# A change to a kernel

A Trainium2 kernel in raw Bass. Each change is traced through the code before it is run; then its result is given, and at the end why.

## The inputs

The reference program's inputs, by name, type and shape:

~~~text
L0_attn_x: float32 [4, 1024, 256]
L0_attn_w_attn: float32 [256, 768]
L0_attn_w_proj: float32 [256, 256]
L0_ffn_wqkv: float32 [2, 256, 1536]
L0_ffn_q_scale: float32 [2, 64]
L0_ffn_k_scale: float32 [2, 64]
L0_ffn_wo: float32 [2, 512, 256]
L0_ffn_ln_g: float32 [2, 256]
L0_ffn_ln_b: float32 [2, 256]
L0_ffn_w1: float32 [2, 256, 1364]
L0_ffn_b1: float32 [2, 1364]
L0_ffn_w2: float32 [2, 682, 256]
L0_ffn_b2: float32 [2, 256]
L1_attn_Wq: float32 [256, 256]
L1_attn_bq: float32 [256]
L1_attn_Wk: float32 [256, 256]
L1_attn_bk: float32 [256]
L1_attn_Wv: float32 [256, 256]
L1_attn_bv: float32 [256]
L1_attn_Wu: float32 [256, 256]
L1_attn_bu: float32 [256]
L1_attn_Wo: float32 [256, 256]
L1_attn_bo: float32 [256]
L1_attn_ln_w: float32 [256]
L1_attn_ln_b: float32 [256]
L1_ffn_W1: float32 [1024, 256]
L1_ffn_b1: float32 [1024]
L1_ffn_W2: float32 [256, 1024]
L1_ffn_b2: float32 [256]
~~~

## The kernel

This version passes the check below. Parts that the changes do not touch are left out, as marked.

~~~python
from contextlib import ExitStack
import numpy as np
import concourse.bass as bass
from concourse import mybir
F32 = mybir.dt.float32
F32R = mybir.dt.float32r
BF16 = mybir.dt.bfloat16
ALU = mybir.AluOpType
ACT = mybir.ActivationFunctionType
AX = mybir.AxisListType
P = 128
B, N, D = 4, 1024, 256
TB = N // P
NT = B * TB
KD = D // P
DEPTH = 2
NRUN = 2 * DEPTH
HEADS, DH = 8, 64
INNER = HEADS * DH
KI = INNER // P
HID = D * 4 * 2 // 3
CH = -(-HID // P)
HTAIL = HID - (CH - 1) * P
TAILG = 64
U = 4
NIT = NT // U
GRP = NIT
# ... lines 28 to 32 left out
CF = FF // P
# ... lines 34 to 36 left out
ATTN = {
    "pe": """sc0+0 pt3-1 k+2 pv2-1 sc1+0 pv3-1 sc2+0 pt0+0 v+2 pt1+0 ot-1 ht+3 qT+1 sc3+0 pv0+0 wo-1 kT+1
             pv1+0 pt2+0 q+3""",
    "dv": """norm_k+1 wo-2 q+2 sum_q+2 rs-1 sc1+0 on-1 k+2 sc2+0 sum_k+2 ot-1 qT+1 sc3+0 ht+3 kT+1 norm_q+2
             sc0+1""",
    "ac": """sc3-1 kT+0 pt2-1 pt3-1 q+2 k+2 sc0+0 sc1+0 pt0+0 v+2 ot-1 qT+1 ht+3 sc2+0 pt1+0""",
    "pl": "add_q+1 add_k+1 sum_k+1",
    "sp": "wo-2 ld+4",
# ... lines 45 to 54 stand in the diff
        self.h = handle
    def inc(self, ins, n=1):
        ins.then_inc(self.h, n)
    def wait(self, e, n):
        e.wait_ge(self.h, n + OFF)
    def wait_alone(self, e, n, passed):
        e.wait_ge(self.h, n + OFF)
        e.sem_inc(passed, 1)
# ... lines 63 to 94 left out
def build(nc, a, out):
    ctx = ExitStack()
    with ctx:
        scope = [ctx]
        def sb(name, shape, dt=F32):
            return scope[-1].enter_context(nc.sbuf_tensor(name, shape, dt))
        def ev(name):
            return Ev(ctx.enter_context(nc.semaphore(name)))
        ya = nc.dram_tensor("ya", (B * (N + 1), P), F32, kind="Internal").ap()
        yb = nc.dram_tensor("yb", (B * (N + 1), P), F32, kind="Internal").ap()
        x_v = a["L0_attn_x"].rearrange("b (t p) c -> p (b t) c", p=P)
        out_v = out.rearrange("b (t p) c -> p (b t) c", p=P)
        bank = [ctx.enter_context(nc.psum_tensor(f"bank{i}", [P, 512], F32)) for i in range(8)]
        X = sb("X", [P, NT, D])
        Y = sb("Y", [P, NT, D])
        raw = sb("raw", [P, 3072])
# ... lines 111 to 120 left out
        mhalf = sb("mhalf", [P, 16])
        eps = sb("eps", [P, TB])
        zrow = sb("zrow", [B, P])
        rotc = sb("rotc", [P, 4, TB, DH])
        scales = sb("scales", [P, 2 * DH])
# ... lines 126 to 131 stand in the diff
        scope.append(ExitStack())
        wq_h, wq_l = sb("wqkv_hi", [P, KD, 3 * INNER], F32R), sb("wqkv_lo", [P, KD, 3 * INNER], F32R)
        wo_h, wo_l = sb("wo_hi", [P, KI, D], F32R), sb("wo_lo", [P, KI, D], F32R)
        rot = sb("rot", [P, 4, TB, DH])
# ... lines 136 to 140 left out
        qk = [sb(f"qk{i}", [P, 2 * INNER]) for i in range(2)]
# ... lines 142 to 145 left out
        V = [sb(f"V{i}", [P, INNER]) for i in range(U)]
# ... lines 147 to 155 left out
        w1_h, w1_l = sb("w1_hi", [P, KD, (2 * CH - 1) * P], F32R), sb("w1_lo", [P, KD, (2 * CH - 1) * P], F32R)
        w2_h, w2_l = sb("w2_hi", [P, CF, D], F32R), sb("w2_lo", [P, CF, D], F32R)
        HB = sb("HB", [P, U, D])
        Xn = sb("Xn", [P, U, D])
        gTh, gTl = sb("gT_hi", [P, KD, 512], F32R), sb("gT_lo", [P, KD, 512], F32R)
# ... lines 161 to 169 stand in the diff
        wa = raw[:, 0:KD * 3 * D].rearrange("p (k n) -> p k n", k=KD)
        wp = raw[:, KD * 3 * D:KD * 4 * D].rearrange("p (k n) -> p k n", k=KD)
        Xn0 = [sb(f"lnx{i}", [P, D]) for i in range(2)]
        st0, mv0, rv0 = sb("st0", [P, 2, 6]), sb("mv0", [P, 2, 2]), sb("rv0", [P, 2])
# ... lines 174 to 184 left out
        dl = sb("delta", [P, 4, 4 * VA])
# ... lines 186 to 206 left out
        us = [sb(f"u{i}", [P, D]) for i in range(2)]
        o1 = [sb(f"o1_{i}", [P, D]) for i in range(2)]
        y1 = [sb(f"y1_{i}", [P, D]) for i in range(2)]
        yT1 = [sb(f"y1T{i}", [P, D]) for i in range(2)]
# ... lines 211 to 217 stand in the diff
        s_st = [ev(f"s_st{i}") for i in range(U)]
        s_stb = ev("s_stb")
        s_x = ev("s_x")
# ... lines 221 to 227 stand in the diff
                      + s_ld + s_st + list(s.values()) + list(s_ln.values()) + list(z.values()) + list(g.values()))
        everything = [x for x in everything if x is not s_init]
        block = ctx.enter_context(nc.Block())
        def program(E, e):
            pe, ac, dv, pl, sp = E == "pe", E == "ac", E == "dv", E == "pl", E == "sp"
            prep = {"raw": 0, "raw2": 0, "small": 0, "A": 0, "B": 0, "V": 0, "P": 0}
            def loop(n, body):
                with e.Fori(0, n) as i:
                    body(i)
            def flat(ap):
                return ap.rearrange("p a c -> p (a c)")
            def tile(buf, T):
                return flat(buf[:, bass.ds(T, 1), :])
# ... lines 241 to 249 left out
            def loaded(which):
                {"raw": s_raw, "raw2": s_raw2, "small": s_small}[which].wait(e, prep[which])
            def dve(f):
                if dv:
                    s_prepV.inc(f())
                prep["V"] += 1
            def act(f):
                if ac:
                    s_prepA.inc(f())
                prep["A"] += 1
# ... lines 260 to 263 left out
            def tens(f):
                if pe:
                    s_prepP.inc(f())
                prep["P"] += 1
            def sync(who, *on):
                if who == E:
                    for x in on:
                        {"V": s_prepV, "A": s_prepA, "B": s_prepB, "P": s_prepP}[x].wait(e, prep[x])
# ... lines 272 to 283 left out
            dve(lambda: e.memset(mhalf[:, :], -0.5))
            dve(lambda: e.memset(eps[:, :], 1e-5))
            dve(lambda: e.memset(zrow[:, :], 0.0))
            for who in ("sp", "pe", "ac", "pl", "dv"):
                sync(who, "V")
            if sp:
                for y in (ya, yb):
                    s_small.inc(e.dma_start(y.rearrange("(b n) c -> b n c", b=B)[:, 0, :], zrow[:, :]), 16)
# ... lines 292 to 333 stand in the diff
                     a["L0_ffn_wqkv"][one, :, :].rearrange("a (k p) n -> p (a k) n", p=P), "raw")
                load(raw2[:, 0:KI * D].rearrange("p (k n) -> p k n", k=KI),
                     a["L0_ffn_wo"][one, :, :].rearrange("a (k p) n -> p (a k) n", p=P), "raw2")
                for i, name in enumerate(("L0_ffn_q_scale", "L0_ffn_k_scale")):
                    load(scales[:, i * DH:(i + 1) * DH], a[name][one, :].to_broadcast([P, DH]), "small")
            def prep_A():
                if not sp:
                    loaded("raw")
                    loaded("raw2")
# ... lines 343 to 345 left out
                for j in range(2):
                    sc_ = scales[:, j * DH:(j + 1) * DH]
                    c_, s_ = rot[:, 2 * j, :, :], rot[:, 2 * j + 1, :, :]
                    c0, s0 = rotc[:, 2 * j, :, :], rotc[:, 2 * j + 1, :, :]
# ... lines 350 to 394 left out
            def attn_steps(run):
                R0 = NT * run
                def ld(T, u):
                    if sp:
                        s["peHT"].wait(e, R0 + T - (U - 1))
                        row = P * T + (T // TB)
                        s_ld[u].inc(e.dma_start(H[u][:, 0:P], tile(Y, T)[:, 0:P]), 16)
                        s_ld[u].inc(e.dma_start(H[u][:, P:D], ya[bass.ds(row, P), :]), 16)
                def ht(T, u):
# ... lines 404 to 508 left out
                def sc_(T, u, gi):
# ... lines 510 to 514 left out
                    if pe:
                        s["dvKT"].wait(e, 2 * G + 2)
                        s["acEX"].wait(e, n - 1)
                        if u == 0:
                            s["plM0"].wait(e, GRP * run + T // U + 1)
# ... lines 520 to 534 left out
                    if ac:
                        s["dvMX"].wait(e, n + 1)
                        s["pePT"].wait(e, n - 1)
                        for i, h in enumerate(hs):
                            ins = e.activation(Pb[gi % 2][:, i * 256:(i + 1) * 256], bk[:, i * 256:(i + 1) * 256], ACT.Exp,
                                               bias=nm[r][:, 2 * gi + i:2 * gi + i + 1], accum_out=sums[r][:, h:h + 1])
# ... lines 541 to 581 left out
                def ot_(T, u):
                    G = R0 + T
                    if pe:
                        s["dvON"].wait(e, G + 1)
                        s["dvY"].wait(e, G)
# ... lines 587 to 595 left out
                def wo_(T, u):
# ... lines 597 to 605 left out
                        s["dvY"].inc(e.tensor_tensor(tile(Y, T), bank[7][:, 0:D], tile(Y, T), ALU.add))
                    if sp:
                        s["dvY"].wait(e, G + 1)
                        row = P * T + (T // TB) + 1
# ... lines 610 to 617 left out
            def pass_A(run):
                def mask_of(it):
                    s["peS"].wait(e, NG * (NT * run + U * it - U) + NG)
# ... lines 621 to 630 left out
                s["dvY"].wait(e, NT * (run + 1))
                if sp:
                    for x in s_st:
                        x.wait(e, 16 * GRP * (run + 1))
            def loads_B(l):
                one = bass.ds(l, 1)
                W1 = raw[:, 0:KD * 2 * HID].rearrange("p (k n) -> p k n", k=KD)
                load(W1, a["L0_ffn_w1"][one, :, :].rearrange("a (k p) n -> p (a k) n", p=P), "raw")
                W2 = raw2[:, 0:CH * D].rearrange("p (k n) -> p k n", k=CH)
                load(W2[:, 0:CH - 1, :], a["L0_ffn_w2"][one, 0:(CH - 1) * P, :].rearrange("a (k p) n -> p (a k) n", p=P), "raw2")
                load(W2[0:HTAIL, CH - 1, :], a["L0_ffn_w2"][one, (CH - 1) * P:HID, :].rearrange("a p n -> (a p) n"), "raw2")
                load(vec[:, 0:KD], a["L0_ffn_ln_g"][one, :].rearrange("a (k p) -> p (a k)", p=P), "small", True)
                load(vec[:, 4:4 + KD], a["L0_ffn_ln_b"][one, :].rearrange("a (k p) -> p (a k)", p=P), "small", True)
                b1 = a["L0_ffn_b1"]
                for j in range(2):
                    load(bias1[:, j * CH:j * CH + CH - 1],
                         b1[one, j * HID:j * HID + (CH - 1) * P].rearrange("a (k p) -> p (a k)", p=P), "small", True)
                    r0 = TAILG * j
# ... lines 649 to 701 stand in the diff
                tens(lambda: e.matmul(bank[0][:, 0:1], ones[:, :], thr[:, 0:1], start=True, stop=True))
                sync("dv", "P")
                dve(lambda: e.tensor_scalar(thr[:, 1:2], bank[0][:, 0:1], 1.0 / (FF * D), 1e-5, ALU.mult, ALU.add))
                sync("dv", "V")
                dve(lambda: e.tensor_scalar(thr[:, 2:3], thr[:, 1:2], 0.5, None, ALU.mult))
                dve(lambda: e.tensor_scalar(thr[:, 3:4], thr[:, 1:2], -0.5, None, ALU.mult))
                sync("dv", "V")
                neg = Y[:, 0:TB, :].rearrange("p t c -> p (t c)")
# ... lines 710 to 713 left out
            def loads_F():
                load(raw[:, 0:CF * D].rearrange("p (c n) -> p c n", c=CF), a["L1_ffn_W1"].rearrange("(c p) n -> p c n", p=P), "raw")
                load(raw2[:, :].rearrange("p (c n) -> p c n", c=KD), a["L1_ffn_W2"].rearrange("(c p) n -> p c n", p=P), "raw2")
            def prep_F():
# ... lines 718 to 731 left out
                for k in range(KD):
                    for c in range(CF):
                        tens(lambda: e.transpose(bank[4 + c // 2][:, (2 * (c % 2) + k) * P:(2 * (c % 2) + k + 1) * P],
                                                 Wb[:, k * FF + c * P:k * FF + (c + 1) * P], identf))
                sync("dv", "P")
                for c in range(CF):
                    src = bank[c // 2][:, 2 * (c % 2) * P:2 * (c % 2) * P + D]
                    dve(lambda: e.tensor_copy(w1_h[:, :, c * P:(c + 1) * P], src.rearrange("p (k f) -> p k f", k=KD)))
                    src2 = bank[4 + c // 2][:, 2 * (c % 2) * P:2 * (c % 2) * P + D]
                    dve(lambda: e.tensor_copy(w2_h[:, c, :], src2))
# ... lines 742 to 748 stand in the diff
                def loadh(n):
                    if sp and l0:
                        s["dvXN"].wait(e, U * (G0 + n))
                        T = U * n
                        s["sHB"].inc(e.dma_start(HB[:, :, 0:P], Y[:, bass.ds(T, U), 0:P]), 16)
                        src = yb[bass.ds(P * T + n // 2, U * P), :].rearrange("(u p) c -> p u c", p=P)
                        s["sHB"].inc(e.dma_start(HB[:, :, P:D], src), 16)
                def hb(n):
                    s["sHB"].wait(e, 32 * (G0 + n + 1))
                def src(n, u):
                    return HB[:, u, :] if l0 else tile(X, U * n + u)
                def ln1(n):
                    G = G0 + n
                    if dv:
# ... lines 763 to 767 left out
                        s["dvST"].wait_alone(e, G + 1, s_passed)
# ... lines 769 to 771 left out
                    if pl:
                        s["dvAG"].wait(e, G + 1)
                        s["plRV"].inc(e.tensor_tensor(rv[:, :], mv[:, :, 1], eps[:, 0:U], ALU.add))
                        s["plRV"].wait(e, 2 * G + 1)
                        s["plRV"].inc(e.tensor_tensor(rv[:, :], rv[:, :], mhalf[:, 0:U], ALU.pow))
                def ln2(n):
                    G = G0 + n
                    if dv:
                        s["plRV"].wait(e, 2 * G + 2)
                        s["peTR"].wait(e, 2 * G)
                        for u in range(U):
                            s["dvXN"].inc(e.tensor_scalar(Xn[:, u, :], src(n, u), mv[:, u, 0:1], rv[:, u:u + 1],
                                                          ALU.subtract, ALU.mult))
                    if pl:
                        if l0:
                            hb(n)
                        else:
                            s["dvXN"].wait(e, U * G + U)
                        v = R[:, bass.ds(U * n, U), :]
                        s["plB2"].inc(e.tensor_tensor(v, v, brow[:, :].unsqueeze(1).to_broadcast([P, U, D]), ALU.add))
                def tr(n):
                    G = G0 + n
                    if pe:
                        s["dvXN"].wait(e, U * G + U)
                        s["dvLO"].wait(e, 2 * G)
                        for k in range(KD):
                            for u in range(U):
                                i = e.transpose(bank[k][:, u * P:(u + 1) * P], Xn[:, u, k * P:(k + 1) * P], identf)
                            s["peTR"].inc(i)
# ... lines 801 to 810 stand in the diff
                        if l0:
                            i = three(o, w1_h[w], w1_l[w], gTh[:, k, :], gTl[:, k, :], k == 0, k == KD - 1)
                        else:
                            e.matmul(o, w1_h[w], gTh[:, k, :], start=(k == 0), stop=False)
                            i = e.matmul(o, w1_h[w], gTl[:, k, :], start=False, stop=(k == KD - 1))
                    return i
                def piece(n, c):
                    ci = cb + nch * n + c
# ... lines 819 to 821 left out
                    tail = l0 and c == CH - 1
                    m = HTAIL if tail else P
                    gp = slice(TAILG, TAILG + HTAIL) if tail else slice(0, P)
                    if pe:
                        if c == 0:
                            s["dvLO"].wait(e, 2 * G + 2)
                        s["dvHD" if l0 else "acU"].wait(e, ci - 1)
# ... lines 829 to 834 left out
                    if l0:
                        if ac:
                            s["peG"].wait(e, ci + 1)
                            s["dvHD"].wait(e, ci - 1)
                            s["acU"].inc(e.activation(gate[p2][0:m, :], bg[gp, :], ACT.Gelu, bias=bias1[gp, CH + c:CH + c + 1]))
                        if dv:
                            s["acU"].wait(e, ci + 1)
                            if not tail:
                                s["peA"].wait(e, (CH - 1) * G + c + 1)
                            s["dvHD"].inc(e.scalar_tensor_tensor(hid[p2][0:m, :], (bg if tail else ba)[0:m, :],
                                                                 bias1[0:m, c:c + 1], gate[p2][0:m, :], ALU.add, ALU.mult))
                            s["dvHD"].wait(e, ci + 1)
                            s["peW2"].wait(e, U * G)
                            s["xxHH"].inc(e.tensor_copy(hidh[0:m, c, :], hid[p2][0:m, :]))
                    else:
                        if ac:
                            s["peG"].wait(e, ci + 1)
                            s["dvHL"].wait(e, ci - 1)
                            s["acU"].inc(e.activation(hid[p2][:, :], bg[:, :], ACT.Relu, bias=bias1[:, c:c + 1]))
                            s["acU"].wait(e, ci + 1)
                            s["peW2"].wait(e, U * G)
                            s["xxHH"].inc(e.activation(hidh[:, c, :], hid[p2][:, :], ACT.Copy))
                    if dv:
                        s["xxHH"].wait(e, ci + 1)
                        if not l0:
                            s["peW2"].wait(e, U * G)
                        s["dvHL"].inc(e.tensor_tensor(hidl[0:m, c, :], hid[p2][0:m, :], hidh[0:m, c, :].bitcast(F32), ALU.subtract))
                def w2_(n):
                    G = G0 + n
                    for u in range(U):
                        i_ = U * G + u
                        o = bank[6 + u % 2][:, 0:D]
                        if pe:
                            s["dvYB"].wait(e, i_ - 1)
                            for c in range(nch):
                                m = HTAIL if (l0 and c == CH - 1) else P
                                if u == 0:
                                    s["dvHL"].wait(e, cb + nch * n + c + 1)
# ... lines 873 to 880 left out
                        if dv:
                            s["peW2"].wait(e, i_ + 1)
                            if u == 0:
                                s["plB2"].wait(e, G + 1)
                            v = tile(R, U * n + u)
                            if l0:
                                s["dvYB"].inc(e.tensor_tensor(v, o, v, ALU.add))
                            else:
                                s["dvYB"].inc(e.scalar_tensor_tensor(v, o, 0.5, v, ALU.mult, ALU.add))
                    if sp and (l0 or final):
                        s["dvYB"].wait(e, U * G + U)
# ... lines 892 to 897 left out
                def group(n, last):
                    if not last:
                        loadh(n + 1)
                    for c in range(nch):
                        piece(n, c)
                        if c == 1 and not last:
                            ln1(n + 1)
                        if c == 3 and not last:
                            ln2(n + 1)
                    if not last:
                        tr(n + 1)
# ... lines 909 to 916 stand in the diff
                s["dvYB"].wait(e, U * (G0 + GRP))
                if (sp or dv) and l0:
                    s_stb.wait(e, 16 * (G0 + GRP))
                if sp and final:
                    s_stb.wait(e, 16 * GRP * (NRUN + 1))
            def merge(c):
                if dv:
                    def body(n):
                        v, w = X[:, bass.ds(U * n, U), :], Y[:, bass.ds(U * n, U), :]
                        s["mdvY"].inc(e.scalar_tensor_tensor(flat(v), flat(w), 0.5, flat(v), ALU.mult, ALU.add))
                    loop(GRP, body)
                s["mdvY"].wait(e, GRP * (c + 1))
            def loads_lin():
                load(wa, a["L0_attn_w_attn"].rearrange("(k p) n -> p k n", p=P), "raw")
                load(wp, a["L0_attn_w_proj"].rearrange("(k p) n -> p k n", p=P), "raw")
            def linear_attention():
                if not sp:
                    loaded("raw")
                act(lambda: e.activation(flat(wa_h[:, :, :]), flat(wa), ACT.Copy))
                act(lambda: e.activation(flat(wp_h[:, :, :]), flat(wp), ACT.Copy))
                for i in range(2):
                    pool(lambda: e.memset(qkp[i][:, :, :, :], 0.0))
                    pool(lambda: e.memset(va[i][:, :, :], 1.0))
                pool(lambda: e.memset(Sbd[:, :, :], 0.0))
# ... lines 941 to 948 stand in the diff
                    r = u % 2
                    if dv:
                        z["dvST"].inc(e.bn_stats(st0[:, r, :], tile(X, T)))
                        z["dvST"].wait_alone(e, T + 1, s_passed)
                        z["dvAG"].inc(e.bn_aggr(mv0[:, r, :], st0[:, r, :]))
                    if pl:
                        z["dvAG"].wait(e, T + 1)
                        z["plRV"].inc(e.tensor_tensor(rv0[:, r:r + 1], mv0[:, r, 1:2], eps[:, 0:1], ALU.add))
                        z["plRV"].wait(e, 2 * T + 1)
                        z["plRV"].inc(e.tensor_tensor(rv0[:, r:r + 1], rv0[:, r:r + 1], mhalf[:, 0:1], ALU.pow))
                def ln2(T, u):
                    r = u % 2
                    if dv:
                        z["plRV"].wait(e, 2 * T + 2)
                        z["peTR"].wait(e, T - 1)
                        z["dvXN"].inc(e.tensor_scalar(Xn0[r][:, :], tile(X, T), mv0[:, r, 0:1], rv0[:, r:r + 1],
                                                      ALU.subtract, ALU.mult))
                def ht(T, u):
                    r = u % 2
                    if pe:
                        z["dvXN"].wait(e, T + 1)
                        z["dvDL"].wait(e, T - 1)
# ... lines 971 to 973 left out
                    if ac:
                        z["peTR"].wait(e, T + 1)
# ... lines 976 to 984 left out
                def qk(T, u):
# ... lines 986 to 998 left out
                def feat(T, u):
                    r = u % 2
                    if dv:
                        z["acEX"].wait(e, T + 1)
                        z["peDL"].wait(e, T - 1)
# ... lines 1004 to 1008 left out
                def v(T, u):
                    r = u % 2
                    if pe:
                        z["dvHT"].wait(e, T + 1)
                        z["dvX"].wait(e, T - 1)
                        z["peV"].inc(proj(bank[2][:, 0:D], h0h[r], h0l[r], wa_h, wa_l, 2 * D, D))
                    if ac:
                        z["peV"].wait(e, T + 1)
                        z["peNU"].wait(e, T - 1)
                        z["acV"].inc(e.activation(va[r][:, :, 0:D0], bank[2][:, 0:D].rearrange("p (h d) -> p h d", h=H0),
                                                  ACT.Copy))
                def tq(T, u, j):
                    r = u % 2
                    if pe:
                        z["dvQK"].wait(e, T + 1)
                        z["dvAT"].wait(e, 4 * (T - 1) + j + 1)
# ... lines 1025 to 1031 left out
                def sc(T, u, g_):
                    r = u % 2
                    if pe:
                        z["acTQ"].wait(e, 2 * T + 2)
                        z["dvAT"].wait(e, 4 * (T - 1) + g_ + 1)
# ... lines 1037 to 1041 left out
                    if dv:
                        z["peAT"].wait(e, 4 * T + g_ + 1)
                        z["peNU"].wait(e, T)
                        z["dvAT"].inc(e.tensor_tensor(
                            at[g_][:, :, :], bank[4 + g_][:, :].rearrange("p (c k) -> p c k", c=4),
                            causal.unsqueeze(1).to_broadcast([P, 4, P]), ALU.mult))
                def delta(T, u):
                    r = u % 2
                    if pe:
                        z["acV"].wait(e, T + 1)
                        z["dvQK"].wait(e, T + 1)
                        z["dvTY"].wait(e, T)
# ... lines 1054 to 1058 left out
                    if dv:
                        z["peDL"].wait(e, T + 1)
                        z["dvSB"].wait(e, T)
                        keep = misc[:, bass.ds(T + MK, 1)]
                        z["dvDL"].inc(e.scalar_tensor_tensor(
                            dl[:, :, :], bank[0][:, 0:4 * 4 * VA].rearrange("p (c x) -> p c x", c=4), keep,
                            blk.unsqueeze(1).to_broadcast([P, 4, 4 * VA]), ALU.mult, ALU.mult))
                def num(T, u):
                    r = u % 2
                    if pe:
                        z["dvSB"].wait(e, T)
                        z["dvAT"].wait(e, 4 * T + 4)
                        z["acV"].wait(e, T + 1)
                        z["dvY"].wait(e, T)
# ... lines 1073 to 1079 left out
                    if dv:
                        z["peNU"].wait(e, T + 1)
                        z["dvDL"].wait(e, T + 1)
                        keep = misc[:, bass.ds(T + MK, 1)]
                        z["dvSB"].inc(e.scalar_tensor_tensor(flat(Sbd[:, :, :]), flat(Sbd[:, :, :]), keep, flat(dl[:, :, :]),
                                                             ALU.mult, ALU.add))
                        x = bank[3][:, 0:H0 * VA].rearrange("p (h d) -> p h d", h=H0)
                        z["dvDN"].inc(e.tensor_scalar(dn[:, :], x[:, :, D0], 1e-6, None, ALU.add))
                        z["dvDN"].wait(e, T + 1)
                        z["dvRC"].inc(e.reciprocal(rc[:, :], dn[:, :]))
                        z["dvRC"].wait(e, T + 1)
                        z["peTY"].wait(e, T)
                        z["dvY"].inc(e.tensor_tensor(y0[:, :].rearrange("p (h d) -> p h d", h=H0), x[:, :, 0:D0],
                                                     rc[:, :].unsqueeze(2).to_broadcast([P, H0, D0]), ALU.mult))
                def ty(T, u):
                    if pe:
                        z["dvY"].wait(e, T + 1)
# ... lines 1097 to 1100 left out
                    if ac:
                        z["peTY"].wait(e, T + 1)
                        z["pePR"].wait(e, T)
                        z["acTY"].inc(e.activation(yTh[:, :], bank[0][:, 0:D], ACT.Copy))
                    if dv:
                        z["acTY"].wait(e, T + 1)
                        z["dvTY"].inc(e.tensor_tensor(yTl[:, :], bank[0][:, 0:D], yTh[:, :].bitcast(F32), ALU.subtract))
                def pr(T, u):
                    if pe:
                        z["dvTY"].wait(e, T + 1)
                        z["acV"].wait(e, before(T + 1) + 1)
                        z["pePR"].inc(proj(bank[2][:, 0:D], yTh, yTl, wp_h, wp_l, 0, D))
# ... lines 1113 to 1124 stand in the diff
                def row(name):
                    return a[name].rearrange("(a n) -> a n", a=1).to_broadcast([P, D])
                load(wkv[:, :, 0:D], w("L1_attn_Wk"), "raw")
                load(wkv[:, :, D:2 * D], w("L1_attn_Wv"), "raw")
                for dst, name in ((wqg, "L1_attn_Wq"), (wug, "L1_attn_Wu"), (wog, "L1_attn_Wo")):
                    load(dst, w(name), "raw")
                for dst, name in ((bkv[:, 0:D], "bk"), (bkv[:, D:2 * D], "bv"), (burow, "bu"), (lnw, "ln_w"), (lnb, "ln_b"),
                                  (borow, "bo")):
                    load(dst, row("L1_attn_" + name), "raw2")
                load(vec[:, 0:KD], a["L1_attn_bq"].rearrange("(k p) -> p k", p=P), "small", True)
            def gated_attention():
# ... lines 1136 to 1141 left out
                def ln1(b):
                    if dv:
# ... lines 1144 to 1146 left out
                        g["dvST"].wait_alone(e, b + 1, s_passed)
# ... lines 1148 to 1150 left out
                    if pl:
                        g["dvAG"].wait(e, b + 1)
                        g["plRV"].inc(e.tensor_tensor(rv1[:, :], mv1[:, :, 1], eps[:, 0:TB], ALU.add))
                        g["plRV"].wait(e, 2 * b + 1)
                        g["plRV"].inc(e.tensor_tensor(rv1[:, :], rv1[:, :], mhalf[:, 0:TB], ALU.pow))
                def ln2(b, t):
                    T = TB * b + t
                    if dv:
                        g["plRV"].wait(e, 2 * b + 2)
                        g["peTR"].wait(e, T - 1)
                        g["dvXN"].inc(e.tensor_scalar(Xn1[t % 2][:, :], tile(X, T), mv1[:, t, 0:1], rv1[:, t:t + 1],
                                                      ALU.subtract, ALU.mult))
                def tr(b, t):
                    T = TB * b + t
                    if pe:
                        g["dvXN"].wait(e, T + 1)
                        g["acHT"].wait(e, T)
                        g["acTY"].wait(e, TB * b)
# ... lines 1169 to 1171 left out
                    if ac:
                        g["peTR"].wait(e, T + 1)
                        g["acHT"].inc(e.activation(h1[:, :, t * P:(t + 1) * P],
                                                   bank[0][:, 0:D].rearrange("p (k x) -> p k x", k=KD), ACT.Copy))
                def kv(b, t):
                    T = TB * b + t
                    o = bank[1 + t % 2]
                    if pe:
                        g["acHT"].wait(e, T + 1)
                        g["dvKV"].wait(e, T - 1)
                        g["dvX"].wait(e, TB * b)
# ... lines 1183 to 1238 left out
                def bo(b):
                    if pl:
                        g["dvXN"].wait(e, TB * b + TB)
# ... lines 1242 to 1261 left out
                def ln3(b):
                    if dv:
                        g["dvS2"].wait_alone(e, TB * b + TB, s_passed)
# ... lines 1265 to 1272 left out
                def u_(b, t):
# ... lines 1274 to 1282 left out
                    if dv:
                        g["plR2"].wait(e, 2 * b + 2)
                        g["acO"].wait(e, TB * b + t + 1)
                        g["dvY"].wait(e, T - 1)
# ... lines 1287 to 1295 left out
                def y_(b, t):
                    T = TB * b + t
                    r = t % 2
                    if dv:
                        g["plO"].wait(e, 2 * T + 2)
                        g["dvU"].wait(e, T + 1)
                        g["peTY"].wait(e, T - 1)
                        g["dvY"].inc(e.tensor_tensor(y1[r][:, :], us[r][:, :], o1[r][:, :], ALU.mult))
                    if pe:
                        g["dvY"].wait(e, T + 1)
                        g["acHT"].wait(e, TB * b + TB)
                        g["acTY"].wait(e, T)
# ... lines 1308 to 1310 left out
                    if ac:
                        g["peTY"].wait(e, T + 1)
                        g["pePR"].wait(e, T - 1)
                        g["acTY"].inc(e.activation(yT1[r][:, :], bank[0][:, 0:D], ACT.Copy))
                def pr(b, t):
# ... lines 1316 to 1318 left out
                    if pe:
                        g["acTY"].wait(e, T + 1)
                        g["dvKV"].wait(e, TB * b + TB)
                        g["dvX"].wait(e, T - 1)
# ... lines 1323 to 1325 left out
                    if dv:
                        g["pePR"].wait(e, T + 1)
                        g["plBO"].wait(e, b + 1)
                        g["dvX"].inc(e.tensor_tensor(tile(X, T), o, tile(X, T), ALU.add))
                def batch(b, last):
# ... lines 1331 to 1348 left out
                    for t in range(TB + 2):
# ... lines 1350 to 1353 left out
                        if t >= 2:
                            pr(b, t - 2)
                ln1(0)
                loop(B - 1, lambda b: batch(b, False))
# ... lines 1358 to 1382 stand in the diff
            gated_attention()
            ffn(NRUN + 1, CH * GRP * NRUN + CF * GRP, False, True)
        @block.tensor
        def _(e):
            program("pe", e)
        @block.scalar
        def _(e):
            program("ac", e)
# ... lines 1391 to 1414 left out
~~~

## The check

Each version is built for the chip and then run in the instruction-level simulator with its race detector on. The run must end, and the outputs must be finite and agree with the reference within bounds. A version can fail by a data race, a semaphore race, a deadlock, NaN or inf, wrong values, a read of memory that it has not written, or a refusal by the build. The simulator fills memory that was never written with NaN and refuses most reads of bytes that still belong to an earlier tile.

## Change 1, to the kernel above

~~~diff
--- before.py
+++ after.py
@@ -45,10 +45,10 @@
 }
 LINEAR = {
     "pe": "sc3+0 delta+0 pr-1 qT+1 kT+1 ht+2 num+0 qk+2 sc0+1 ty+0 sc1+1 v+1 sc2+1",
-    "dv": "ln1+3 ty-1 sc2+0 feat+1 sc3+0 delta+0 ln2+3 ht+2 num+0 pr-1 qk+2 sc0+1 sc1+1",
+    "dv": "ln1+3 ty-1 sc2+0 feat+1 sc3+0 delta+0 ln2+3 ht+2 num+0 pr-1 y_norm-2 qk+2 sc0+1 sc1+1 y_stats-1",
     "ac": "v+0 qk+1 qT+1 ht+2 kT+1 ty+0",
-    "pl": "ln1+3",
-    "sp": "",
+    "pl": "ln1+3 y_stats-1",
+    "sp": "y_norm-2",
 }
 class Ev:
     def __init__(self, handle):
@@ -126,6 +126,10 @@
         brow = sb("brow", [P, D])
         vec = sb("vec", [P, 32])
         bias1 = sb("bias1", [P, 2 * CH + 4])
+        stats = [sb(f"stats{i}", [P, U, 6]) for i in range(2)]
+        meanvar = [sb(f"meanvar{i}", [P, U, 2]) for i in range(2)]
+        rstd = [sb(f"rstd{i}", [P, U]) for i in range(2)]
+        st, mv, rv = stats[0], meanvar[0], rstd[0]
         s_init = ev("init")
         s_raw, s_raw2, s_small = ev("raw"), ev("raw2"), ev("small")
         s_prepA, s_prepB, s_prepV, s_prepP = ev("prepA"), ev("prepB"), ev("prepV"), ev("prepP")
@@ -161,9 +165,7 @@
         gate = [sb(f"gate{i}", [P, 512]) for i in range(2)]
         hid = [sb(f"hid{i}", [P, 512]) for i in range(2)]
         hidh, hidl = sb("hid_hi", [P, CF, 512], F32R), sb("hid_lo", [P, CF, 512], F32R)
-        st = sb("stats", [P, U, 6])
-        mv = sb("meanvar", [P, U, 2])
-        rv = sb("rstd", [P, U])
+        gF = [sb(f"gT_full{k}", [P, 512]) for k in range(KD)]
         thr = sb("thr", [P, 4])
         scope.pop().close()
         scope.append(ExitStack())
@@ -211,7 +213,7 @@
         scope.pop().close()
         names = """peHT acHT dvHT peQK acSQ dvRT dvSS plAD plRN dvQN peKT acKT dvKT peV acV peS dvMX acEX pePT acPT pePV
         dvRS dvON peOT acOT dvOT peWO dvY plM0
-        dvST dvAG plRV dvXN peTR acHI dvLO peG peA acU dvHD xxHH dvHL peW2 dvYB plB2 sHB
+        dvST dvAG plRV dvXN peTR acHI dvLO dvGH peG peA acU dvHD xxHH dvHL peW2 dvYB plB2 sHB
         mdvY""".split()
         s = {n: ev("s_" + n) for n in names}
         s_ld = [ev(f"s_ld{i}") for i in range(U)]
@@ -221,7 +223,8 @@
         s_passed = ctx.enter_context(nc.semaphore("s_passed"))
         s_ln = {n: ev("s_ln" + n) for n in ("dvX", "dvST", "dvAG", "plRV", "dvXN", "sST")}
         z = {n: ev("z_" + n) for n in """dvST dvAG plRV dvXN peTR acHT dvHT peQK peV dvMN acEX dvQK acV peTQ acTQ
-        peAT dvAT peNU peDL dvDL dvSB dvDN dvRC dvY peTY acTY dvTY pePR dvX""".split()}
+        peAT dvAT peNU peDL dvDL dvSB dvDN dvRC dvY peTY acTY dvTY pePR dvX
+        dvYS dvYA plYR dvYN""".split()}
         g = {n: ev("g_" + n) for n in """dvST dvAG plRV dvXN peTR acHT peKV dvKV acK peKK dvC peQ acQ peO dvS2 dvA2 acO
         plR2 peU dvO plO dvU dvY peTY acTY pePR dvX plBO""".split()}
         everything = ([s_init, s_raw, s_raw2, s_small, s_prepA, s_prepB, s_prepV, s_prepP, s_stb, s_x]
@@ -292,42 +295,47 @@
             prep["small"] += 32
             if sp:
                 loaded("small")
-            def ln_pass(c):
-                def body(n):
-                    GG = GRP * c + n
+            def ln_pass():
+                def stats_of(n, r):
+                    if dv:
+                        for u in range(U):
+                            i = e.bn_stats(stats[r][:, u, :], tile(X, U * n + u))
+                        s_ln["dvST"].inc(i)
+                        s_ln["dvST"].wait_alone(e, n + 1, s_passed)
+                        for u in range(U):
+                            i = e.bn_aggr(meanvar[r][:, u, :], stats[r][:, u, :])
+                        s_ln["dvAG"].inc(i)
+                    if pl:
+                        s_ln["dvAG"].wait(e, n + 1)
+                        s_ln["plRV"].inc(e.tensor_tensor(rstd[r][:, :], meanvar[r][:, :, 1], eps[:, 0:U], ALU.add))
+                        s_ln["plRV"].wait(e, 2 * n + 1)
+                        s_ln["plRV"].inc(e.tensor_tensor(rstd[r][:, :], rstd[r][:, :], mhalf[:, 0:U], ALU.pow))
+                def norm(n, r):
                     T = U * n
+                    if dv:
+                        s_ln["plRV"].wait(e, 2 * n + 2)
+                        for u in range(U):
+                            s_ln["dvXN"].inc(e.tensor_scalar(tile(Y, T + u), tile(X, T + u), meanvar[r][:, u, 0:1],
+                                                             rstd[r][:, u:u + 1], ALU.subtract, ALU.mult))
                     if sp:
-                        s_ln["dvXN"].wait(e, U * (GG + 1))
+                        s_ln["dvXN"].wait(e, U * (n + 1))
                         dst = ya[bass.ds(P * T + n // 2 + 1, U * P), :].rearrange("(u p) c -> p u c", p=P)
                         s_ln["sST"].inc(e.dma_start(dst, Y[:, bass.ds(T, U), P:D]), 16)
-                    if dv:
-                        if c == 0:
-                            s_x.wait(e, 16 * GRP)
-                        for u in range(U):
-                            i = e.bn_stats(st[:, u, :], tile(X, T + u))
-                        s_ln["dvST"].inc(i)
-                        s_ln["dvST"].wait_alone(e, GG + 1, s_passed)
-                        for u in range(U):
-                            i = e.bn_aggr(mv[:, u, :], st[:, u, :])
-                        s_ln["dvAG"].inc(i)
-                        s_ln["plRV"].wait(e, 2 * GG + 2)
-                        for u in range(U):
-                            i = e.tensor_scalar(tile(Y, T + u), tile(X, T + u), mv[:, u, 0:1], rv[:, u:u + 1],
-                                                ALU.subtract, ALU.mult)
-                            s_ln["dvXN"].inc(i)
-                    if pl:
-                        s_ln["dvAG"].wait(e, GG + 1)
-                        s_ln["plRV"].inc(e.tensor_tensor(rv[:, :], mv[:, :, 1], eps[:, 0:U], ALU.add))
-                        s_ln["plRV"].wait(e, 2 * GG + 1)
-                        s_ln["plRV"].inc(e.tensor_tensor(rv[:, :], rv[:, :], mhalf[:, 0:U], ALU.pow))
-                if c == 0 and sp:
-                    for n in range(GRP):
-                        s_x.inc(e.dma_start(X[:, U * n:U * n + U, :], x_v[:, U * n:U * n + U, :]), 16)
+                def two(i, last):
+                    stats_of(2 * i + 1, 1)
+                    norm(2 * i, 0)
+                    if not last:
+                        stats_of(2 * i + 2, 0)
+                    norm(2 * i + 1, 1)
+                if dv:
+                    s_x.wait(e, 16 * GRP)
                 if dv or pl or sp:
-                    loop(GRP, body)
-                s_ln["dvXN"].wait(e, NT * (c + 1))
+                    stats_of(0, 0)
+                    loop(GRP // 2 - 1, lambda i: two(i, False))
+                    two(GRP // 2 - 1, True)
+                s_ln["dvXN"].wait(e, NT)
                 if sp:
-                    s_ln["sST"].wait(e, 16 * GRP * (c + 1))
+                    s_ln["sST"].wait(e, 16 * GRP)
             def loads_A(l):
                 one = bass.ds(l, 1)
                 load(raw[:, :].rearrange("p (k n) -> p k n", k=KD),
@@ -649,53 +657,30 @@
                     load(bias1[r0:r0 + HTAIL, j * CH + CH - 1:j * CH + CH],
                          b1[one, j * HID + (CH - 1) * P:(j + 1) * HID].rearrange("a p -> p a"), "small", True)
                 load(brow[:, :], a["L0_ffn_b2"][one, :].to_broadcast([P, D]), "small")
-            def prep_B():
+            def prep_w1():
                 W1 = raw[:, 0:KD * 2 * HID].rearrange("p (k n) -> p k n", k=KD)
+                if not sp:
+                    loaded("raw")
+                    loaded("small")
+                main = (CH - 1) * P
+                pieces = [(main, HID, main), (0, 0, main), (2 * main, main, HTAIL), (2 * main + TAILG, HID + main, HTAIL)]
+                dve(lambda: e.memset(w1_h[:, :, 2 * main:].bitcast(F32), 0.0))
+                dve(lambda: e.memset(w1_l[:, :, 2 * main:].bitcast(F32), 0.0))
+                for i, (d0, s0, n) in enumerate(pieces):
+                    if i == 2:
+                        sync("ac", "V")
+                    act(lambda: e.activation(w1_h[:, :, d0:d0 + n], W1[:, :, s0:s0 + n], ACT.Copy))
+                    sync("dv", "A", "V")
+                    dve(lambda: e.tensor_tensor(w1_l[:, :, d0:d0 + n], W1[:, :, s0:s0 + n],
+                                                w1_h[:, :, d0:d0 + n].bitcast(F32), ALU.subtract))
+            def prep_w2():
                 W2 = raw2[:, 0:CH * D].rearrange("p (k n) -> p k n", k=CH)
                 if not sp:
-                    loaded("raw")
                     loaded("raw2")
-                    loaded("small")
-                sync("pe", "V")
-                tail = (CH - 1) * P
-                for j in range(2):
-                    for c in range(CH):
-                        m = P if c < CH - 1 else HTAIL
-                        r0 = TAILG * j if c == CH - 1 else 0
-                        for k in range(KD):
-                            col = j * HID + c * P
-                            tens(lambda: e.matmul(bank[0][r0:r0 + m, j * CH + c:j * CH + c + 1],
-                                                  W1[:, k, col:col + m], vec[:, 4 + k:5 + k],
-                                                  start=(k == 0), stop=(k == KD - 1)))
-                sync("dv", "P")
-                for j in range(2):
-                    w = slice(j * CH, j * CH + CH - 1)
-                    dve(lambda: e.tensor_tensor(bias1[:, w], bias1[:, w], bank[0][:, w], ALU.add))
-                    r = slice(TAILG * j, TAILG * j + HTAIL)
-                    w2_ = slice(j * CH + CH - 1, j * CH + CH)
-                    dve(lambda: e.tensor_tensor(bias1[r, w2_], bias1[r, w2_], bank[0][r, w2_], ALU.add))
-                for k in range(KD):
-                    dve(lambda: e.tensor_scalar(W1[:, k, :], W1[:, k, :], vec[:, k:k + 1], None, ALU.mult))
-                sync("ac", "V")
-                main = (CH - 1) * P
-                pieces = [(0, 0, main), (main, HID, main), (2 * main, main, HTAIL), (2 * main + TAILG, HID + main, HTAIL)]
-                dve(lambda: e.memset(w1_h[:, :, 2 * main:].bitcast(F32), 0.0))
-                dve(lambda: e.memset(w1_l[:, :, 2 * main:].bitcast(F32), 0.0))
-                sync("ac", "V")
-                for d0, s0, n in pieces:
-                    act(lambda: e.activation(w1_h[:, :, d0:d0 + n], W1[:, :, s0:s0 + n], ACT.Copy))
-                act(lambda: e.activation(w2_h[:, 0:CH - 1, :], W2[:, 0:CH - 1, :], ACT.Copy))
-                act(lambda: e.activation(w2_h[0:HTAIL, CH - 1, :], W2[0:HTAIL, CH - 1, :], ACT.Copy))
-                sync("dv", "A", "V")
-                for d0, s0, n in pieces:
-                    dve(lambda: e.tensor_tensor(w1_l[:, :, d0:d0 + n], W1[:, :, s0:s0 + n],
-                                                w1_h[:, :, d0:d0 + n].bitcast(F32), ALU.subtract))
-                dve(lambda: e.tensor_tensor(w2_l[:, 0:CH - 1, :], W2[:, 0:CH - 1, :],
-                                            w2_h[:, 0:CH - 1, :].bitcast(F32), ALU.subtract))
-                dve(lambda: e.tensor_tensor(w2_l[0:HTAIL, CH - 1, :], W2[0:HTAIL, CH - 1, :],
-                                            w2_h[0:HTAIL, CH - 1, :].bitcast(F32), ALU.subtract))
-                for who in ("pe", "ac", "pl", "dv", "sp"):
-                    sync(who, "A", "V", "P")
+                for rows, c in ((slice(0, P), slice(0, CH - 1)), (slice(0, HTAIL), slice(CH - 1, CH))):
+                    act(lambda: e.activation(w2_h[rows, c, :], W2[rows, c, :], ACT.Copy))
+                    sync("dv", "A")
+                    dve(lambda: e.tensor_tensor(w2_l[rows, c, :], W2[rows, c, :], w2_h[rows, c, :].bitcast(F32), ALU.subtract))
             def ternary(W):
                 dve(lambda: e.tensor_reduce(thr[:, 0:1], W, AX.X, ALU.add, apply_absolute_value=True))
                 sync("pe", "V")
@@ -742,7 +727,7 @@
                 dve(lambda: e.tensor_scalar(brow[:, :], brow[:, :], 0.5, None, ALU.mult))
                 for who in ("pe", "ac", "pl", "dv", "sp"):
                     sync(who, "A", "V", "P")
-            def ffn(pas, cb, l0, final=False):
+            def ffn(pas, cb, l0, final=False, next_loads=None):
                 nch = CH if l0 else CF
                 G0 = GRP * pas
                 R = Y if l0 else X
@@ -801,10 +786,19 @@
                     for k in range(KD):
                         if ac:
                             s["peTR"].wait(e, 2 * G + k + 1)
-                            s["acHI"].inc(e.activation(gTh[:, k, :], bank[k][:, :], ACT.Copy))
+                            if l0:
+                                s["acHI"].inc(e.activation(gF[k][:, :], bank[k][:, :], ACT.Identity,
+                                                           bias=vec[:, 4 + k:5 + k], scale=vec[:, k:k + 1]))
+                            else:
+                                s["acHI"].inc(e.activation(gTh[:, k, :], bank[k][:, :], ACT.Copy))
                         if dv:
                             s["acHI"].wait(e, 2 * G + k + 1)
-                            s["dvLO"].inc(e.tensor_tensor(gTl[:, k, :], bank[k][:, :], gTh[:, k, :].bitcast(F32), ALU.subtract))
+                            full = bank[k]
+                            if l0:
+                                full = gF[k]
+                                s["dvGH"].inc(e.tensor_copy(gTh[:, k, :], full[:, :]))
+                                s["dvGH"].wait(e, 2 * G + k + 1)
+                            s["dvLO"].inc(e.tensor_tensor(gTl[:, k, :], full[:, :], gTh[:, k, :].bitcast(F32), ALU.subtract))
                 def w1mm(o, col):
                     for k in range(KD):
                         w = (slice(None), k, slice(col, col + P))
@@ -909,8 +903,15 @@
                     w2_(n)
                 loadh(0)
                 ln1(0)
+                if l0:
+                    prep_w1()
                 ln2(0)
                 tr(0)
+                if l0:
+                    prep_w2()
+                    for who in ("pe", "ac", "dv", "sp"):
+                        sync(who, "A", "V")
+                    next_loads()
                 group(0, False)
                 loop(GRP - 2, lambda i: group(i + 1, False))
                 group(GRP - 1, True)
@@ -941,8 +942,9 @@
                 sync("dv", "A")
                 dve(lambda: e.tensor_tensor(flat(wa_l[:, :, :]), flat(wa), flat(wa_h[:, :, :]).bitcast(F32), ALU.subtract))
                 dve(lambda: e.tensor_tensor(flat(wp_l[:, :, :]), flat(wp), flat(wp_h[:, :, :]).bitcast(F32), ALU.subtract))
-                for who in ("pe", "ac", "dv"):
-                    sync(who, "B", "V")
+                for who in ("pe", "ac", "dv", "sp"):
+                    sync(who, "B", "V", "A")
+                loads_A(0)
                 causal = misc[:, MC:MC + P]
                 blk = misc[:, MB:MB + 4 * VA]
                 def ln1(T, u):
@@ -1113,12 +1115,36 @@
                     if dv:
                         z["pePR"].wait(e, T + 1)
                         z["dvX"].inc(e.tensor_tensor(tile(X, T), bank[2][:, 0:D], tile(X, T), ALU.add))
-                f = {"ln1": ln1, "ln2": ln2, "ht": ht, "qk": qk, "feat": feat, "v": v, "delta": delta, "num": num,
+                def y_stats(T, u):
+                    r = u % 2
+                    if dv:
+                        z["dvX"].wait(e, T + 1)
+                        z["dvYS"].inc(e.bn_stats(stats[1][:, r, :], tile(X, T)))
+                        z["dvYS"].wait_alone(e, T + 1, s_passed)
+                        z["dvYA"].inc(e.bn_aggr(meanvar[1][:, r, :], stats[1][:, r, :]))
+                    if pl:
+                        z["dvYA"].wait(e, T + 1)
+                        z["plYR"].inc(e.tensor_tensor(rstd[1][:, r:r + 1], meanvar[1][:, r, 1:2], eps[:, 0:1], ALU.add))
+                        z["plYR"].wait(e, 2 * T + 1)
+                        z["plYR"].inc(e.tensor_tensor(rstd[1][:, r:r + 1], rstd[1][:, r:r + 1], mhalf[:, 0:1], ALU.pow))
+                def y_norm(T, u):
+                    r = u % 2
+                    if dv:
+                        z["plYR"].wait(e, 2 * T + 2)
+                        z["dvYN"].inc(e.tensor_scalar(tile(Y, T), tile(X, T), meanvar[1][:, r, 0:1],
+                                                      rstd[1][:, r:r + 1], ALU.subtract, ALU.mult))
+                    if sp:
+                        z["dvYN"].wait(e, T + 1)
+                        row = P * T + (T // TB) + 1
+                        s_ln["sST"].inc(e.dma_start(ya[bass.ds(row, P), :], tile(Y, T)[:, P:D]), 16)
+                f = {"y_stats": y_stats, "y_norm": y_norm, "ln1": ln1, "ln2": ln2, "ht": ht, "qk": qk, "feat": feat, "v": v, "delta": delta, "num": num,
                      "ty": ty, "pr": pr, "qT": by(tq, 0), "kT": by(tq, 1)}
                 for g_ in range(4):
                     f[f"sc{g_}"] = by(sc, g_)
                 pipeline(LINEAR, f)
-                z["dvX"].wait(e, NT)
+                z["dvYN"].wait(e, NT)
+                if sp:
+                    s_ln["sST"].wait(e, 16 * (GRP + NT))
             def loads_gate():
                 def w(name):
                     return a[name].rearrange("(k p) n -> p k n", p=P)
@@ -1358,25 +1384,22 @@
                 batch(B - 1, True)
                 g["dvX"].wait(e, NT)
             loads_A(0)
+            if sp:
+                for n in range(GRP):
+                    s_x.inc(e.dma_start(X[:, U * n:U * n + U, :], x_v[:, U * n:U * n + U, :]), 16)
             for c in range(2):
-                ln_pass(c)
                 for l in range(DEPTH):
                     run = DEPTH * c + l
                     prep_A()
+                    if run == 0:
+                        ln_pass()
                     loads_B(l)
                     pass_A(run)
-                    prep_B()
-                    if l + 1 < DEPTH:
-                        loads_A(l + 1)
-                    elif c == 0:
-                        loads_lin()
-                    else:
-                        loads_F()
-                    ffn(run, CH * GRP * run, True)
+                    following = (lambda: loads_A(l + 1)) if l + 1 < DEPTH else loads_lin if c == 0 else loads_F
+                    ffn(run, CH * GRP * run, True, next_loads=following)
                 merge(c)
                 if c == 0:
                     linear_attention()
-                    loads_A(0)
             prep_F()
             loads_gate()
             ffn(NRUN, CH * GRP * NRUN, False)
~~~

### Trace

1. The hunks in order.
   - LINEAR gains `y_norm-2` and `y_stats-1` on dv, `y_stats-1` on pl, `y_norm-2` on sp.
   - `stats`, `meanvar`, `rstd` become outer pairs; `st, mv, rv` name slot 0.
   - The ffn scope loses its three statistics tiles and gains `gF`, 2 x 2 KiB.
   - Semaphores `dvGH`, `dvYS`, `dvYA`, `plYR`, `dvYN` are new.
   - `ln_pass` becomes two-slot and runs once.
   - `prep_B` splits into `prep_w1` and `prep_w2`; the matmul that folded the LN bias and the scaling of W1 are gone.
   - `tr` applies the affine on ac into `gF`, and dv makes `gTh` and `gTl`.
   - `ffn` calls the two preps and then `next_loads`.
   - `linear_attention` calls `loads_A(0)` early and writes the next normalised Y and `ya`.
   - The main loop is reordered, and the X loads move to the front.

2. `ln_pass`, with GRP = 8. The sequence is `stats_of(0,0)`, the loop over i = 0..2, then `two(3, True)`.
   - i = 0 gives stats 1 (slot 1), norm 0, stats 2 (slot 0), norm 1. A middle trip, i = 1, gives stats 3, norm 2, stats 4, norm 3. The last gives stats 7, norm 6, norm 7.
   - pl raises `plRV` to 2n+2 for group n, and `norm` waits for 2n+2, so norm 0 waits for 2 and norm 7 for 16.
   - Can stats 2 overwrite `meanvar[0]` too early? pl's read of group 0 ended before `plRV` 2, which norm 0 waited for, and norm 0's own reads come earlier on dv than the `bn_stats` that raises `dvST` 3, which dv waits for before group 2's `bn_aggr`. pl writes `rstd[0]` for group 2 only after `dvAG` 3, which dv raises after norm 0. Both reuses are ordered.
   - `dvXN` ends at 32 = NT and `sST` at 128 = 16*GRP. Row `P*T + n//2 + 1` gives batch n//2 for two groups of four tiles each.
   - X: dv waits `s_x` for 128, the total of all eight loads, so no partial count is trusted.

3. Run order. `prep_A`, `ln_pass`, `loads_B`, `pass_A`: all engines wait `dvXN` NT, and sp waits `sST`, before any `ld` reads Y or `ya`. In run 2 no `ln_pass` is called, so Y must come from step 8.

4. `prep_w1`. HID = 682, CH = 6, HTAIL = 42, main = 640.
   - Pieces write columns 640..1280, 0..640, 1280..1322 and 1344..1386. The memsets zero 1280..1408 in both halves.
   - Does ac write 1280..1322 before the memset lands? At i = 2, `sync("ac", "V")` waits for both memsets and two subtractions. Those subtractions need only ac pieces 0 and 1, already issued, so no cycle forms.
   - The subtraction into `w1_l` waits `sync("dv", "A", "V")`, covering its memset.
   - `loaded("raw")` and `loaded("small")` run on every engine but sp. So ac has `vec`, pl has `brow`, and dv and ac have `bias1` before use.
   - The removed `sync("pe", "V")` and P waits served the removed matmuls only.

5. Start of `ffn`. The ffn tiles share space with the attention scope. `loadh(0)` and `ln1(0)` now come before any prep sync.
   - `pass_A` ends with `s["dvY"].wait(e, NT * (run + 1))` on every engine, and sp also waits all `s_st`. The last `dvY` follows the last `peWO`, which consumes the chain of ac, pl and dv work. The bodies of several attention steps are left out; the printed lines show this final wait covering them.
   - ac order is w1, `tr(0)`, w2. dv order is `ln1(0)`, w1, `ln2(0)`, `tr(0)`, w2. PE does `tr(0)`, then waits A and V. `tr(0)` needs only `Xn`, so no engine waits for something behind itself.
   - PE's first matmul with `w1` or `w2` follows its sync over all prep counts.

6. The new `tr`. ac: `ACT.Identity` with `bias=vec[:, 4+k:5+k], scale=vec[:, k:k+1]`, PSUM to SBUF. The Trainium skill's ScalarE page allows per-partition pointer operands for both. The result is g*xn + b, and W1 is no longer scaled while b1 is no longer augmented, so the algebra agrees.
   - Count for G = 0: `acHI` 1, 2; `dvGH` 1, 2; `dvLO` 1, 2. For G = 8 (run 1) `dvGH` waits for 17, and sixteen came from run 0. L1 passes never touch `dvGH`.
   - Is `gF[k]` overwritten while dv still reads it? ac waits `peTR` 2G+k+1, and PE's transpose waited `dvLO` 2G, which follows both dv reads of the previous group.
   - Is `gTh` overwritten under PE? dv's copy follows `acHI`, hence `peTR`, issued on PE after the previous group's `w1` matmuls, which read `gTh`; the skill's TensorE page has matmuls complete in program order.
   - dv reads `gTh` after waiting `dvGH`; PE reads it after `dvLO` 2G+2.
   - In the L0 passes the bank is now read by ac only, and `dvLO` follows that read transitively.

7. `next_loads`. sp syncs A and V after `prep_w2`, so every ac and dv read of `raw` and `raw2` has ended; PE reads neither now. The lambda is called within the same trip of `l`. `loads_lin` at run 1 and `loads_F` at run 3 meet the same wait.
   - In `linear_attention`, `raw` holds `wa` and `wp`; their readers are ac copies and dv subtractions, and sp is now in `sync(who, "B", "V", "A")`. `loads_A(0)` can overwrite them, since the pipeline reads `wa_h`, `wa_l`, `wp_h`, `wp_l`. `raw2` was freed in run 1's `ffn`, `scales` after `prep_A`.

8. `y_stats` and `y_norm`. In trip i dv does `pr(i-1)`, `y_norm(i-2)`, later `y_stats(i-1)`.
   - `y_stats(T)` waits `dvX` T+1, raised earlier in the same trip on dv. `dvYS` is waited before `bn_aggr`.
   - Slot reuse: `y_stats(2)` writes slot 0 in trip 3, after `y_norm(0)` in trip 2, which waited `plYR` 2; `y_norm(0)`'s reads of `meanvar[1]` are covered by the `dvYS` 3 wait before `bn_aggr`. pl rewrites `rstd[1]` column 0 only after `dvYA` 3, also later than `y_norm(0)`.
   - Does pl's order close a cycle? pl does `ln1(i+3)` then `y_stats(i-1)`. dv's `ln1(i+3)` opens trip i, and `y_norm(i-2)` needs pl's `y_stats(i-2)` from trip i-1, fed at the end of dv trip i-1. pl is never asked for something behind a dv wait on itself.
   - Last tile: `plYR` 64, `dvYN` 32, awaited by all engines; `sST` reaches 128 + 512 = 640 = 16*(8+32). Row `P*T + T//TB + 1` agrees with `wo_`.
   - Does Y still serve anyone? `merge` read it earlier on dv; the stores to `yb` were awaited by `s_stb` on sp and dv. Old `ya` reads were consumed in run 1.
   - The body of `pipeline` is left out. ATTN already uses offsets from -2 to +4, so -2 is within what the printed schedules use.

9. End of linear attention. `dvYN` NT follows the last `dvX`, so it orders more than the old wait; `prep_A` may reuse the space. The new semaphores lie in `s` and `z`, both in `everything`.

10. Space. The ffn scope grows by about 4 KiB less the moved tiles, and other scopes by 288 bytes. The total cannot be formed, since many allocations are left out.

11. Weighing. No printed line leaves an access unordered or a count short. The riskiest new access is dv's write of `gTh` beside PE's reads of the previous group, closed by `s["peTR"].wait(e, 2 * G + k + 1)` ahead of `acHI`. Next is the early `loads_A(0)`, closed by sp's new sync. Remaining doubt lies in space and the unseen `pipeline`. The forecast is that the version passes.

Verdict before the run: it passes the check (chance of passing: 79 in 100).

### Result

The version passed the check.

## Why change 1 passed

A near version failed with a data race:

~~~text
RaceCondition: Single-core race (core 0)
READ(X) without proper synchronization with prior op WRITE(X) which is DVE instruction #2213, but this READ is only synchronized with DVE instructions through #2212.
Prior Instruction I-19552 : DVE TensorTensor wait:S[z_pePR]>=17 out=[dt.float32@X_set:[[8192, 128], [1, 256]]] in=[dt.float32@bank2_set:[[512, 128], [1, 256]], dt.float32@X_set:[[8192, 128], [1, 256]]] op=AluOpType.add  update:S[z_dvX]++1
Current Instruction I-19562 : DVE BNStats out=[dt.float32@stats1_set:[[24, 128], [1, 6]]] in=[dt.float32@X_set:[[8192, 128], [1, 256]]]  update:S[z_dvYS]++1
~~~

From that version to this one:

~~~diff
--- before.py
+++ after.py
@@ -1119,4 +1119,5 @@
                     r = u % 2
                     if dv:
+                        z["dvX"].wait(e, T + 1)
                         z["dvYS"].inc(e.bn_stats(stats[1][:, r, :], tile(X, T)))
                         z["dvYS"].wait_alone(e, T + 1, s_passed)
~~~

The near version breaks inside `y_stats`. On dv, `pr` raises `z["dvX"]` with `e.tensor_tensor(tile(X, T), bank[2][:, 0:D], tile(X, T), ALU.add)`. Later in the same trip `e.bn_stats(stats[1][:, r, :], tile(X, T))` reads that tile. Both run on the Vector engine, so only program order links them. `z["dvX"].wait(e, T + 1)` makes the read wait for the add's own increment.

The near version lacks just that line. Its message names the pair: I-19552, the TensorTensor that writes X and updates `z_dvX`, and I-19562, the BNStats that updates `z_dvYS`. The read is synchronised through DVE #2212, one short of #2213.

The deciding rule comes from the message: the checker wants a wait or an explicit drain even between two instructions of the Vector engine when the later one reads what the earlier one writes. The Trainium skill's VectorE page agrees in principle, since it says the DRAIN does not make a same-engine read-after-write safe. It also measures that one intervening DVE op removes the staleness. `qk`'s `tensor_scalar` and the `sc` multiplies stand between the two here, so harm on a chip from the near version is unproven (not run).

The trace in hindsight. No step's conclusion is false, but step 8 appears to name the wrong buffer in "the stores to `yb` were awaited by `s_stb`". `loadh` reads `yb` after `pass_A` waits `s_st`, and run 1's `ld` reads `ya` with no `ln_pass` in that run. So `s_st` should cover the stores to `yb`, and `s_stb` those of `ffn` to `ya`; the store lines themselves are left out. The sync queue awaits both, dv waits `s_stb` too, and dv's `sHB` wait is on loads that sp issued after its `s_st` waits, so the conclusion stands.

Step 8 decided it, by "`y_stats(T)` waits `dvX` T+1, raised earlier in the same trip on dv". It closed the pair that the near version breaks, though without saying that program order alone would not do. Step 11 ranked `gTh` and the early `loads_A(0)` above it; both are closed by the lines it names.

Recounted: `plYR` 64, `dvYN` 32, `sST` 640 and `dvGH` 17 for G = 8 all hold.

Step 5 rested partly on left-out attention bodies, step 8 on the left-out `pipeline`, and step 10 on an unformed total. The pass settles all three for the checker: the build found space, and the offset of -2 ran.

To carry over. When a statistics step is appended after an in-place update on the same Vector engine, check that a wait that covers the update of that tile, such as one on the update's own semaphore, or an explicit drain comes before it, because program order alone does not satisfy the race detector.
